# A change to a kernel

A Trainium2 kernel in raw Bass. Each change is traced through the code before it is run; then its result is given, and at the end why.

## The inputs

From the reference program:

~~~python
kernel_name = 'mk_conv_attn_hybrid_d2_conv_nchw512_r4_aa1917'
~~~

The reference program's inputs, by name, type and shape:

~~~text
x: float32 [4, 128, 16, 16]
L0_conv_wf: float32 [32, 128]
L0_conv_bf: float32 [32]
L0_conv_gf: float32 [32]
L0_conv_betaf: float32 [32]
L0_conv_mf: float32 [32]
L0_conv_vf: float32 [32]
L0_conv_wg: float32 [32, 128]
L0_conv_bg: float32 [32]
L0_conv_gg: float32 [32]
L0_conv_betag: float32 [32]
L0_conv_mg: float32 [32]
L0_conv_vg: float32 [32]
L0_conv_wh: float32 [32, 128]
L0_conv_bh: float32 [32]
L0_conv_wv: float32 [128, 32]
L0_conv_bv: float32 [128]
L1_attn_Wk: float32 [128, 128]
L1_attn_bk: float32 [128]
L1_attn_Wq: float32 [128, 128]
L1_attn_bq: float32 [128]
L1_attn_Wv: float32 [128, 128]
L1_attn_bv: float32 [128]
L1_ffn_Wg: float32 [128, 8]
L1_ffn_W1: float32 [8, 128, 512]
L1_ffn_W2: float32 [8, 512, 128]
~~~

## The kernel

This version passes the check below. Parts that the changes do not touch are left out, as marked.

~~~python
import concourse.bass as bass
from concourse import mybir
from contextlib import ExitStack
def conv_attention_moe_kernel(
    nc: bass.Bass,
    x: bass.AP,
    wf: bass.AP, bf: bass.AP, gf: bass.AP, betaf: bass.AP, mf: bass.AP, vf: bass.AP,
    wg: bass.AP, bg: bass.AP, gg: bass.AP, betag: bass.AP, mg: bass.AP, vg: bass.AP,
    wh: bass.AP, bh: bass.AP, wv: bass.AP, bv: bass.AP,
    Wk: bass.AP, bk: bass.AP, Wq: bass.AP, bq: bass.AP, Wv: bass.AP, bvalue: bass.AP,
    Wgate: bass.AP, W1: bass.AP, W2: bass.AP,
    out: bass.AP,
):
    fp32 = mybir.dt.float32
    fp16 = mybir.dt.float16
# ... lines 16 to 21 left out
    B, C, H, W = x.shape
    N = H * W
    P = 128
    A = N // P
    T = B * A
    MID = wf.shape[0]
    E, _, F = W1.shape
    FC = F // P
    NH = 2
# ... lines 31 to 37 stand in the diff
    TOPS = 8
    BN_EPS = 1e-5
    LN_EPS = 1e-5
    NEG = -1e30
    XS = 16.0
    WS = 256.0
# ... lines 44 to 54 stand in the diff
    GS = 256.0
# ... lines 56 to 61 stand in the diff
    def half(h):
# ... lines 63 to 88 stand in the diff
        branches_high:3 rec0:0 attention_low:0 max0:2 max0:3 rec0:1 add0:0 stats0:0 aggr0:0
        add0:1 stats0:1 rec0:2 aggr0:1 norm0:0 rec0:3 value_bias_low:0 norm0:1 normT_copy:0
# ... lines 91 to 105 stand in the diff
            step, k = word.split(":")
            yield step, int(k)
    ctx = ExitStack()
    with ctx:
        def sb(name, shape, dt=fp32):
            return ctx.enter_context(nc.sbuf_tensor(name, shape, dt))
        def sb_in(place, name, shape, dt=fp32):
            return place.enter_context(nc.sbuf_tensor(name, shape, dt))
        def sem(name):
            return ctx.enter_context(nc.semaphore(name))
# ... lines 116 to 137 left out
        ident = sb("ident", [P, P])
# ... lines 139 to 177 left out
        rec1 = sb("rec1", [P, T])
        prob1 = sb("prob1", [P, B, LW])
        t1 = sb("t1", [P, T, P])
        st1 = sb("st1", [P, T, 6])
        mv1 = sb("mv1", [P, T, 2])
# ... lines 183 to 189 stand in the diff
        gap = sb("gap", [P, T, 1])
        tanh = sb("tanh", [P, T, 1])
        g = sb("g", [P, 2, T])
        gw = sb("gw", [P, 2, T, E])
        gate = sb("gate", [P, T, E])
        oh = sb("oh", [P, 2, T, E])
        chosen = sb("chosen", [P, ST, E], fp16)
        whole = sb("whole", [P, E])
        before = sb("before", [P, E + 1, E])
        fill = sb("fill", [P, E + 1, E])
        first = sb("first", [P, E + 1])
# ... lines 201 to 223 left out
        slot_gate = sb("slot_gate", [P, NB])
        row_half = rows[:, :, 0:LEAD + P].bitcast(fp16)
        row_z = row_half[:, :, META:META + 2 * P]
        row_meta = rows[:, :, LEAD + P:LEAD + ROW]
        picked = sb("picked", [P, GB, 2])
        W1f = sb("W1f", [P, E, F])
# ... lines 230 to 235 stand in the diff
            xl = sb_in(attention, "xl", [P, B, N], fp16)
            fg = sb_in(attention, "fg", [MK, 2, 2, N])
# ... lines 238 to 240 left out
        with ExitStack() as experts:
            xg = sb_in(experts, "xg", [P, NB - GB, ROW])
            pick = sb_in(experts, "pick", [P, PR, SN], fp16)
            xz = sb_in(experts, "xz", [P, 2, 2 * P], fp16)
# ... lines 245 to 250 stand in the diff
        slot_z = xg[:, :, 0:P].bitcast(fp16)
        slot_meta = xg[:, :, P:ROW]
        bank = [ctx.enter_context(nc.psum_tensor(f"bank{i}", [P, 512], fp32)) for i in range(8)]
        pS = pPT = pU = pYT = pKQ = pL = pR = pZ = bank[0:4]
        pV = [bank[4], bank[5], bank[4], bank[5]]
# ... lines 256 to 273 stand in the diff
        bn_in = sem("bn_in")
# ... lines 275 to 279 left out
        w_in = [sem(f"w_in{e}") for e in range(E)]
# ... lines 281 to 350 left out
        zT_done = sem("zT_done")
# ... lines 352 to 360 left out
        zT_ready = sem("zT_ready")
        rows_high_ready = sem("rows_high_ready")
        rows_low_ready = sem("rows_low_ready")
# ... lines 364 to 368 left out
        chosen_ready = sem("chosen_ready")
# ... lines 370 to 373 left out
        gate_row_ready = sem("gate_row_ready")
# ... lines 375 to 380 stand in the diff
        row_ready = sem("row_ready")
        slot_at_ready = sem("slot_at_ready")
        meta_ready = sem("meta_ready")
# ... lines 384 to 391 left out
        outl_ready = sem("outl_ready")
        sum_done = sem("sum_done")
        total_ready = sem("total_ready")
        total_dve = sem("total_dve")
        dense_ready = sem("dense_ready")
        w1h_ready = sem("w1h_ready")
        w1l_ready = sem("w1l_ready")
        ws_ready = sem("ws_ready")
        wl_pool = sem("wl_pool")
        up_done = sem("up_done")
        hid_ready = sem("hid_ready")
        down_done = sem("down_done")
# ... lines 404 to 413 stand in the diff
            return picked[:, n, 0:1] if n < GB else slot_meta[:, n - GB, 0:1]
        def w1_low(e):
            return (wl_pool, e + 1) if e < POOL_WEIGHTS else (w1l_ready, e - POOL_WEIGHTS + 1)
# ... lines 417 to 421 left out
        def _(sync):
# ... lines 423 to 436 left out
            for e in range(E):
                sync.dma_start(W1f[:, e, :], W1[e, :, :]).then_inc(w_in[e], 16)
                sync.dma_start(W2f[:, e, :].rearrange("p (c d) -> p c d", c=FC),
                               W2[e, :, :].rearrange("(c p) d -> p c d", p=P)).then_inc(w_in[e], 16)
            sync.wait_ge(zero_row_set, 1)
            sync.dma_start(rows_dram.rearrange("(n p) c -> p n c", p=P)[:, GB:NB, :],
                           zero_row[:, :].unsqueeze(1).broadcast_to([P, NB - GB, ROW])).then_inc(zeros_out, 16)
            sync.wait_ge(scattered, 16 * 2 * ST)
            for q in range(len(LOADS)):
                r = slice(sum(LOADS[:q]), sum(LOADS[:q + 1]))
# ... lines 447 to 460 stand in the diff
            pool.memset(ident[:, :], 0.0).then_inc(zero_set, 1)
# ... lines 462 to 521 left out
            def rstd(b, mv, ve, rs, mv_ready, ve_ready, rs_ready):
                r = slice(A * b, A * b + A)
                pool.wait_ge(mv_ready, b + 1)
                pool.tensor_scalar(ve[:, r], mv[:, r, 1], LN_EPS, None, ALU.add).then_inc(ve_ready, 1)
# ... lines 526 to 529 left out
            def residual(b):
                r = slice(A * b, A * b + A)
                pool.wait_ge(y_ready, b + 1)
# ... lines 533 to 545 stand in the diff
                pool.wait_ge(zeros_out, 16)
# ... lines 547 to 551 left out
            def branches_low(b):
                pool.wait_ge(fgh_ready, b + 1)
                for w, r in ((0, 2), (1, 1)):
                    q = slice(r * MID, (r + 1) * MID)
                    last = pool.tensor_tensor(fg3[q, b, w, :], fg[q, b % 2, w, :], fg3[q, b, w, :],
                                              ALU.subtract)
                last.then_inc(fg3_ready, 1)
# ... lines 559 to 566 stand in the diff
                pool.tensor_tensor(W1l[:, e, :], W1f[:, e, :], W1h[:, e, :], ALU.subtract).then_inc(wl_pool, 1)
            steps = {"weights_scale": weights_scale, "first_weights_low": first_weights_low,
                     "branches_low": branches_low, "bn_pow": bn_pow, "rstd0": rstd_0,
                     "residual": residual, "rstd1": rstd_1, "slot_constants": slot_constants, "first_constants": first_constants, "scatter": scatter,
# ... lines 571 to 576 stand in the diff
            def tokens_high(h):
                act.wait_ge(x_in[h], 16)
                act.activation(xh[:, half(h), :], xT[:, half(h), :], ACT.Copy).then_inc(xh_ready, 1)
            def attention_high(_):
                act.wait_ge(attnw_in, ATTNW_IN)
                act.activation(awh[:, :], aw[:, :], ACT.Copy, scale=WS).then_inc(awh_ready, 1)
            def value_bias_high(_):
                act.wait_ge(bias_row_in, 32)
                act.activation(value_bias[:, :], bvalue_rows[:, :], ACT.Copy,
                               scale=WS).then_inc(value_bias_h_ready, 1)
# ... lines 587 to 591 left out
            def branch_copy(h):
                r = slice(h * HT, (h + 1) * HT)
                act.wait_ge(hv_done, h + 1)
                act.activation(hv[:, r, :].rearrange("p t n -> p (t n)"), pHV[h][:, :], ACT.Copy,
                               scale=1.0 / WS).then_inc(hv_ready, 1)
# ... lines 597 to 615 left out
            def norm_high(b):
                act.wait_ge(yT_done, b + 1)
                act.activation(yTh[:, b, :], pYT[b][:, 0:N], ACT.Copy, scale=XS).then_inc(yTh_ready, 1)
            def keys_copy(b):
                act.wait_ge(kq_done, b + 1)
                act.activation(kT[:, b, :], pKQ[b][:, 0:N], ACT.Identity,
                               scale=1.0 / (XS * WS), bias=bias_cols[:, 0:1]).then_inc(kq_ready, 1)
                act.activation(qT[:, b, :], pKQ[b][:, N:2 * N], ACT.Identity,
                               scale=1.0 / (XS * WS), bias=bias_cols[:, 1:2]).then_inc(kq_ready, 1)
            def exp_1(b):
                act.wait_ge(nmax1_ready, A * (b + 1))
                for a in range(A):
                    i = A * b + a
# ... lines 629 to 634 stand in the diff
            def rows_high(b):
                r = sorted_tiles(b)
                act.wait_ge(z_ready, b + 1)
                act.activation(row_z[:, r, 0:P], z[:, DT + r.start:DT + r.stop, :],
                               ACT.Copy).then_inc(rows_high_ready, 1)
            def tanhs(_):
# ... lines 641 to 655 stand in the diff
                act.activation(outh[:, n % YR, :], pDN[n % 2][:, 0:P], ACT.Copy,
                               scale=slot_gate[:, n:n + 1]).then_inc(outh_ready, 1)
            def total_copy():
                act.wait_ge(sum_done, NB)
                act.activation(total[:, 2 * N:3 * N], bank[3][:, 0:N], ACT.Copy).then_inc(total_ready, 1)
                act.activation(total[:, 3 * N:4 * N], bank[3][:, N:2 * N], ACT.Copy).then_inc(total_ready, 1)
            def weights(e):
                if e < POOL_WEIGHTS:
                    act.wait_ge(ws_ready, e + 1)
                else:
# ... lines 666 to 678 stand in the diff
                    act.wait_ge(turn_done, n - 1)
                act.activation(xz[:, n % 2, :], pGET[:, META:META + 2 * P], ACT.Copy).then_inc(xz_ready, 1)
            steps = {"tokens_high": tokens_high, "branch_copy": branch_copy, "tokens_copy": tokens_copy,
# ... lines 682 to 688 stand in the diff
                block(n)
            for n in range(NB - 2, NB):
# ... lines 691 to 693 left out
        def _(dve):
# ... lines 695 to 814 left out
            def scale_values(b):
# ... lines 816 to 822 left out
            def add_1(b):
                dve.wait_ge(r_done, b + 1)
                dve.wait_ge(ty_ready, b + 1)
                dve.tensor_tensor(t1[:, A * b:A * b + A, :].rearrange("p a n -> p (a n)"),
                                  pR[b][:, 0:A * P],
                                  ty[:, A * b:A * b + A, :].rearrange("p a n -> p (a n)"),
                                  ALU.add).then_inc(t1_ready, 1)
# ... lines 830 to 835 left out
            def top_two(k):
                r = ROUTED[k]
                dve.wait_ge(rt_done, k + 1)
                for i in range(r.start, r.stop):
                    dve.max(top[:, i, :], pRT[k][:, (i - r.start) * E:(i - r.start + 1) * E]).then_inc(top_ready, 1)
                dve.wait_ge(top_ready, r.stop)
# ... lines 842 to 848 stand in the diff
                index = topi[:, :, 0:2].rearrange("p t k -> p k t").unsqueeze(3).broadcast_to([P, 2, T, E])
                lane = iota_e[:, :].unsqueeze(1).unsqueeze(1).broadcast_to([P, 2, T, E])
                dve.wait_ge(iota_set, 1)
                dve.tensor_tensor(oh[:, :, :, :], index, lane, ALU.is_equal).then_inc(oh_ready, 1)
                dve.wait_ge(oh_ready, 1)
                dve.tensor_tensor(chosen[:, :, :], oh[:, 0, DT:T, :], oh[:, 1, DT:T, :],
                                  ALU.add).then_inc(chosen_ready, 1)
            def gates(_):
# ... lines 857 to 865 stand in the diff
                                  ALU.mult).then_inc(gw_ready, 1)
                dve.wait_ge(gw_ready, 1)
                dve.tensor_tensor(gate[:, :, :], gw[:, 0, :, :], gw[:, 1, :, :], ALU.add).then_inc(gate_ready, 1)
                dve.wait_ge(gate_ready, 1)
                dve.wait_ge(token_set, 2)
                dve.tensor_scalar(row_half[:, :, 1:1 + E], gate[:, DT:T, :], GS, None,
                                  ALU.mult).then_inc(gate_row_ready, 1)
                dve.wait_ge(gate_row_ready, 1)
                dve.scalar_tensor_tensor(out=row_half[:, :, 2 + E:2 + 2 * E], in0=gate[:, DT:T, :], scalar=GS,
                                         in1=row_half[:, :, 1:1 + E], op0=ALU.mult,
# ... lines 876 to 887 stand in the diff
                if n >= PR:
# ... lines 889 to 893 left out
            def gathered(n):
# ... lines 895 to 897 left out
                dve.tensor_reduce(picked[:, n, :], parts[:, 0:2 + n:1 + n, :], AX.X, ALU.add).then_inc(picked_ready, 1)
# ... lines 899 to 901 left out
            def first_slots(_):
# ... lines 903 to 916 left out
            def slots(_):
# ... lines 918 to 932 left out
            def blocks(_):
# ... lines 934 to 938 left out
                with nc.allow_low_precision(reason="counts of at most E - 1"):
                    dve.tensor_reduce(block_row[:, :], passed[:, :, :], AX.X, ALU.add).then_inc(row_ready, 1)
            def slot_gates(_):
# ... lines 942 to 946 left out
                dve.tensor_tensor(more[:, :], second[:, :], slot_meta[:, :, 2], ALU.mult).then_inc(slot_step, 1)
                dve.wait_ge(slot_step, 11)
                dve.tensor_tensor(slot_gate[:, GB:NB], more[:, :], slot_meta[:, :, 1],
                                  ALU.add).then_inc(slot_gate_ready, 1)
# ... lines 951 to 960 stand in the diff
                    dve.wait_ge(sum_done, n - GR + 1)
# ... lines 962 to 973 stand in the diff
                if n + 1 < GB:
                    turn_copy(n + 1)
# ... lines 976 to 981 left out
                spread_tokens(n)
# ... lines 983 to 1009 stand in the diff
                     "fold_prepare": fold_prepare, "fold_copy": fold_copy,
                     "max0": max_0, "rec0": rec_0, "add0": add_0,
                     "stats0": stats_0, "aggr0": aggr_0, "norm0": norm_0, "normT_copy": normT_copy,
                     "max1": max_1, "rec1": rec_1,
                     "scale_values": scale_values, "add1": add_1, "stats1": stats_1, "aggr1": aggr_1,
# ... lines 1015 to 1021 stand in the diff
                block(n)
            for n in range(NB - 2, NB):
# ... lines 1024 to 1026 left out
        def _(pe):
# ... lines 1028 to 1129 left out
            def values(b):
# ... lines 1131 to 1139 left out
            def logits(b):
# ... lines 1141 to 1150 left out
            def read(b):
# ... lines 1152 to 1157 left out
            def finalT(b):
# ... lines 1159 to 1162 left out
                last.then_inc(zT_done, 1)
            def route(k):
                pe.wait_ge(attnw_in, ATTNW_IN)
                pe.wait_ge(vals_ready, B)
                r = ROUTED[k]
                pe.wait_ge(zT_ready, r.stop // A)
# ... lines 1169 to 1171 left out
                last.then_inc(rt_done, 1)
# ... lines 1173 to 1179 stand in the diff
                    last = pe.matmul(o[:, i + 1:ST + 1, :], all_ones[:, :],
                                     chosen[:, i:i + 1, :].broadcast_to([P, ST - i, E]),
                                     start=False, stop=(i == ST - 1), skip_group_check=True)
                last.then_inc(places_done, 1)
# ... lines 1184 to 1189 stand in the diff
            expert = {n: n for n in range(E)}
            def experts_of(q):
                pe.wait_ge(row_ready, 1)
                _, values = nc.values_load_multi_w_load_instructions(
# ... lines 1194 to 1197 left out
            def turn(n):
# ... lines 1199 to 1206 left out
                else:
                    pe.wait_ge(xg_in[load_of(n)], 16)
                    if n == GB:
                        pe.wait_ge(xz_ready, GB)
                        pe.wait_ge(picked_ready, GB)
                    else:
                        pe.wait_ge(zg_ready, n - 1)
                    rows_of = slot_z[:, n - GB, :]
# ... lines 1215 to 1243 stand in the diff
                    pe.wait_ge(rows_high_ready, B)
                    pe.wait_ge(rows_low_ready, B)
                    pe.wait_ge(gate_row_ready, 2)
                    pe.wait_ge(topi_ready, T - A)
                else:
                    pe.wait_ge(xz_ready, n)
# ... lines 1250 to 1255 left out
            def up_block(n):
                e = expert[n]
# ... lines 1258 to 1264 stand in the diff
                    pe.matmul(o, W1h[:, e, ch], zg[:, n % XR, 0:P], start=True, stop=False)
                    pe.matmul(o, W1h[:, e, ch], zg[:, n % XR, P:2 * P], start=False, stop=False)
                    last = pe.matmul(o, W1l[:, e, ch], zg[:, n % XR, 0:P], start=False, stop=True)
# ... lines 1268 to 1278 stand in the diff
                pe.wait_ge(spread_ready, n + 1)
# ... lines 1280 to 1284 left out
            def block(n):
# ... lines 1286 to 1291 stand in the diff
                    turn(n + 2)
# ... lines 1293 to 1298 left out
            steps = {"convsT": convsT, "convs": convs, "bnT": bnT, "foldT": foldT, "fold": fold_convs,
# ... lines 1300 to 1306 stand in the diff
            for n in range(NB):
# ... lines 1308 to 1337 left out
~~~

## The check

Each version is built for the chip and then run in the instruction-level simulator with its race detector on. The run must end, and the outputs must be finite and agree with the reference within bounds. A version can fail by a data race, a semaphore race, a deadlock, NaN or inf, wrong values, a read of memory that it has not written, or a refusal by the build. The simulator fills memory that was never written with NaN and refuses most reads of bytes that still belong to an earlier tile. The race detector takes semaphore waits and drains, with what follows from them, as order. Queue order serves between TensorE's matmuls and transposes, except in the row-tile case below; on another engine it does not order a compute instruction's write after an earlier compute instruction's read, whatever the distance. It also counts as data races, when nothing orders them, two engines on one PSUM bank and 32-partition quadrant, reads included; two matmuls from different row tiles of one tiling mode into one bank and quadrant; and two Pool instructions in which different Q7 cores both read or both write the same 16 partitions, the cores being counted from each operand's start partition. A wait on an engine's compute instruction covers its earlier compute instructions. Most reads of SBUF or PSUM bytes last written under another tensor's name are refused, padding included.

## Change 1, to the kernel above

~~~diff
--- before.py
+++ after.py
@@ -31,7 +31,7 @@
     HBT = B // NH
     HT = T // NH
     HN = HT * P
-    DT = 1
+    DT = 2
     DN = DT * P
     ST = T - DT
     SN = ST * P
@@ -44,11 +44,11 @@
     x_v = x.rearrange("b c h w -> c b (h w)")
     out_v = out.rearrange("b c h w -> c b (h w)")
     NB = (2 * SN + E * (P - 1)) // P
-    NBR = 16
+    NBR = 12
     assert NB - E < NBR
     S = NB * P
     ROW = P + 4
-    GB = 5
+    GB = 3
     LOADS = (2, 3, 4, 4, 3)
     assert GB + sum(LOADS) == NB
     META = 2 * (E + 1)
@@ -56,6 +56,8 @@
     LEAD = META // 2
     BIG = 1.5 * 2.0 ** 30
     XR, GR, YR, PR = 3, 4, 2, 2
+    UNITS = E * FC
+    LAG = 3
     rows_dram = nc.dram_tensor("rows_dram", [S, ROW], fp32).ap()
     def row(v, n=1):
         return v.rearrange("(a n) -> a n", a=n)
@@ -63,26 +65,29 @@
         return slice(h * HBT, (h + 1) * HBT)
     HB = 4
     LOW = 32
-    POOL_WEIGHTS = 3
-    SCALED_FIRST = 2
+    POOL_WEIGHTS = 2
+    W2_ORDER = tuple(range(GB, E)) + tuple(range(GB))
     TENSOR_ORDER = """
         tokens:0 convsT:0 bnT:0 convs:0 convs:1 convs:2 foldT:0 convs:3 scores:0 fold:0
         scores:1 tokens:1 probsT:0 branch:0 scores:2 probsT:1 scores:3 mix:0 mix:1 probsT:2
         branch:1 probsT:3 normT:0 mix:2 normT:1 mix:3 keys:0 values:0 keys:1 logits:0
         normT:2 values:1 logits:1 normT:3 keys:2 values:2 read:0 logits:2 keys:3 read:1
-        values:3 logits:3 finalT:0 read:2 dense_up:0 finalT:1 read:3 dense_up:1 dense_down:0 finalT:2
-        dense_up:2 finalT:3 route:0 route:1 dense_down:1 dense_up:3 places:0 dense_down:2 dense_up:4
-        dense_down:3 dense_up:5 residual:0 dense_down:4 gather:0 dense_up:6 dense_down:5 turn:0 dense_up:7
-        gather:1 dense_down:6 dense_down:7"""
+        values:3 logits:3 finalT:0 read:2 finalT:1 read:3 unit:0 route:0 unit:1 unit:2 finalT:2
+        unit:3 finalT:3 route:1 unit:4 route:2 unit:5 unit:6 places:0 unit:7 unit:8 unit:9 unit:10
+        unit:11 unit:12 unit:13 unit:14 unit:15 unit:16 unit:17 unit:18 unit:19 unit:20 residual:0
+        unit:21 unit:22 unit:23 unit:24 unit:25 gather:0 unit:26 unit:27 unit:28 turn:0 unit:29
+        gather:1 unit:30 unit:31"""
     SCALAR_ORDER = """
         tokens_high:0 tokens_high:1 relus:0 relus:1 relus:2 tokens_copy:0 relus:3 exp0:0
         tokens_copy:1 attention_high:0 exp0:1 probsT_copy:0 branch_copy:0 probsT_copy:1
         exp0:2 exp0:3 probsT_copy:2 branch_copy:1 value_bias_high:0 probsT_copy:3
         norm_high:0 norm_high:1 keys_copy:0 keys_copy:1 weights:0 norm_high:2 exp1:0
-        norm_high:3 keys_copy:2 exp1:1 weights:1 keys_copy:3 exp1:2 turned_copy:0 exp1:3 dense:0
-        turned_copy:1 rows_high:0 rows_high:1 dense:1 turned_copy:2 rows_high:2 turned_copy:3 rows_high:3
-        dense:2 tanh:0 dense:3 dense:4 weights:2 dense:5 weights:3 gathered:0 dense:6 weights:4
-        dense:7 gathered:1 weights:5"""
+        norm_high:3 keys_copy:2 exp1:1 weights:1 keys_copy:3 exp1:2 weights:2 exp1:3 final_copy:0
+        turned_copy:0 turned_copy:1 unit:0 rows_high:1 unit:1 unit:2 turned_copy:2 rows_high:2 unit:3
+        turned_copy:3 rows_high:3 unit:4 unit:5 unit:6 weights:3 unit:7 tanh:0 unit:8 unit:9 weights:4
+        unit:10 unit:11 unit:12 weights:5 unit:13 unit:14 unit:15 weights:6 unit:16 unit:17
+        unit:18 weights:7 unit:19 unit:20 unit:21 unit:22 down_weights:3 unit:23 unit:24 unit:25
+        gathered:0 unit:26 down_weights:4 unit:27 unit:28 unit:29 gathered:1 unit:30 unit:31 down_weights:5"""
     VECTOR_ORDER = """
         convs_copy:0 tokens_split:0 bn_copy:0 bn_fold:0 tokens_split:1 branches_high:0
         branches_high:1 fold_prepare:0 branches_high:2 max0:0 fold_copy:0 max0:1
@@ -91,15 +96,17 @@
         add0:2 stats0:2 normT_copy:1 aggr0:2 add0:3 stats0:3 aggr0:3 norm0:2 max1:0 norm0:3
         normT_copy:2 rec1:0 scale_values:0 max1:1 normT_copy:3 add1:0 rec1:1 scale_values:1
         stats1:0 max1:2 aggr1:0 add1:1 stats1:1 aggr1:1 rec1:2 norm1:0 max1:3 scale_values:2
-        norm1:1 rec1:3 scale_values:3 add1:2 stats1:2 aggr1:2 add1:3 stats1:3 aggr1:3
-        norm1:2 norm1:3 top_two:0 top_two:1 chosen:0 gates:0 gate_rows:0 places:0 first_slots:0 pick:0 slots:0
-        pick:1 gathered:0 blocks:0 turn_copy:0 weights_low:3 gate_output:0 gathered:1 weights_low:4"""
+        norm1:1 tokens_low:0 rec1:3 scale_values:3 add1:2 stats1:2 aggr1:2 add1:3 stats1:3 aggr1:3
+        norm1:2 norm1:3 weights_low:2 top_two:0 top_two:1 top_two:2 chosen:0 weights_low:3 gates:0
+        places:0 first_slots:0 slots:0 gate_rows:0 weights_low:4 gate_output:0 blocks:0 pick:0
+        weights_low:5 pick:1 gate_output:2 weights_low:6 weights_low:7 gate_output:4
+        gathered:0 down_weights_low:3 turn_copy:0 gathered:1 down_weights_low:4"""
     GPSIMD_ORDER = """
         bn_pow:0 branches_low:0 branches_low:1 branches_low:2 branches_low:3 first_constants:0
         rstd0:0 rstd0:1 weights_scale:0 rstd0:2 rstd0:3 residual:0 residual:1 weights_scale:1
         slot_constants:0 first_weights_low:0 rstd1:0 rstd1:1 residual:2 residual:3 first_weights_low:1
-        rstd1:2 rstd1:3 rows_low:0 rows_low:1 rows_low:2 rows_low:3 weights_scale:2 first_weights_low:2
-        scatter:0 scatter:1 scatter:2 scatter:3 scatter:4 scatter:5 scatter:6"""
+        rstd1:2 rstd1:3 rows_low:1 rows_low:2 rows_low:3 scatter:0 scatter:1 scatter:2 scatter:3
+        scatter:4 scatter:5"""
     WARM_UP = 4
     def in_order(order):
         for word in order.split():
@@ -183,7 +190,9 @@
         ve1 = sb("ve1", [P, T])
         rstd1 = sb("rstd1", [P, T])
         z = sb("z", [P, T, P])
-        acc = sb("acc", [P, P])
+        acc = sb("acc", [P, DT, P])
+        zh = sb("zh", [P, DN], fp16)
+        zl = sb("zl", [P, DN], fp16)
         zT = sb("zT", [P, T * P])
         top = sb("top", [P, T, TOPS])
         topi = sb("topi", [P, T, TOPS], u32)
@@ -230,6 +239,9 @@
         W2f = sb("W2f", [P, E, F])
         W1h = sb("W1h", [P, E, F], fp16)
         W1l = sb("W1l", [P, E, F], fp16)
+        W2hl = sb("W2hl", [P, E, FC, 2, P], fp16)
+        hidh = sb("hidh", [P, HB, FC * P], fp16)
+        hidl = sb("hidl", [P, HB, FC * P], fp16)
         with ExitStack() as attention:
             xT = sb_in(attention, "xT", [P, B, N])
             xh = sb_in(attention, "xh", [P, B, N], fp16)
@@ -245,6 +257,7 @@
             zg = sb_in(experts, "zg", [P, XR, 2 * P], fp16)
             spread = sb_in(experts, "spread", [P, GR, SN], fp16)
             outh = sb_in(experts, "outh", [P, YR, P], fp16)
+            rest = sb_in(experts, "rest", [P, YR, P])
             outl = sb_in(experts, "outl", [P, YR, P], fp16)
             total = sb_in(experts, "total", [P, T * P])
             hid = sb_in(experts, "hid", [P, HB, FC * P])
@@ -256,18 +269,18 @@
         pFG = bank[0:4]
         pX = [bank[5], bank[4]]
         pHV = [bank[6], bank[6]]
-        pRT = [bank[5], bank[4]]
+        pRT = [bank[5], bank[2], bank[4]]
         pWF, pBN, pWV, pFOLD = bank[2], bank[3], bank[4], bank[6]
         pWARM = bank[7]
         pUP = [bank[0], bank[1]]
         pDN = [bank[6], bank[7]]
-        S2 = 3
+        S2 = ST - 4
         pSUM = [bank[2][:, i * P:(i + 1) * P] for i in range(S2)] + \
                [bank[3][:, i * P:(i + 1) * P] for i in range(ST - S2)]
         pSUMS = ((bank[2][:, 0:S2 * P], slice(0, S2 * P)), (bank[3][:, 0:(ST - S2) * P], slice(S2 * P, SN)))
         pGET = bank[5]
         pTURN = [bank[4], bank[5]]
-        ROUTED = (slice(0, T - A), slice(T - A, T))
+        ROUTED = (slice(0, T - 2 * A), slice(T - 2 * A, T - A), slice(T - A, T))
         PLACES = slice(A * E, (A + ST + 1) * E)
         x_in = [sem(f"x_in{h}") for h in range(NH)]
         wfg_in = sem("wfg_in")
@@ -375,6 +388,14 @@
         pick_ready = sem("pick_ready")
         gather_done = sem("gather_done")
         xz_ready = sem("xz_ready")
+        zh_ready = sem("zh_ready")
+        zl_ready = sem("zl_ready")
+        w2h_ready = sem("w2h_ready")
+        w2l_ready = sem("w2l_ready")
+        high_ready = sem("high_ready")
+        low_pool = sem("low_pool")
+        low_dve = sem("low_dve")
+        rest_ready = sem("rest_ready")
         picked_ready = sem("picked_ready")
         block_gate_ready = sem("block_gate_ready")
         slot_step = sem("slot_step")
@@ -404,10 +425,15 @@
         acc_added = sem("acc_added")
         out_stored = sem("out_stored")
         block = ctx.enter_context(nc.Block())
+        def low_block(n):
+            return (low_pool if n % 2 else low_dve), len(range(GB + (n - GB) % 2, n + 1, 2))
+        def dense_out(e):
+            return pDN[e // 2 % 2][:, e % 2 * DN:(e % 2 + 1) * DN]
         def load_of(n):
             return next(q for q in range(len(LOADS)) if n - GB < sum(LOADS[:q + 1]))
         def sorted_tiles(b):
             return slice(max(A * b, DT) - DT, A * (b + 1) - DT)
+        SB0 = DT // A
         def turn_bank(n):
             return pTURN[0] if n < GB else pTURN[(n - GB + 1) % 2]
         def token_of(n):
@@ -447,14 +473,15 @@
                 sync.dma_start(xg[:, r, :], rows_dram.rearrange("(n p) c -> p n c", p=P)[:, GB + r.start:GB + r.stop, :]
                                ).then_inc(xg_in[q], 16)
             sync.wait_ge(dense_ready, 1)
-            sync.dma_start(out_v[:, 0, 0:P], total[:, 0:P]).then_inc(out_stored, 16)
+            sync.dma_start(out_v[:, 0, 0:DN], total[:, 0:DN]).then_inc(out_stored, 16)
             sync.wait_ge(total_dve, 1)
-            sync.dma_start(out_v[:, 0, P:N], total[:, P:N]).then_inc(out_stored, 16)
+            if DN < N:
+                sync.dma_start(out_v[:, 0, DN:N], total[:, DN:N]).then_inc(out_stored, 16)
             sync.dma_start(out_v[:, 1, :], total[:, N:2 * N]).then_inc(out_stored, 16)
             for k in range(2):
                 sync.wait_ge(total_ready, k + 1)
                 sync.dma_start(out_v[:, 2 + k, :], total[:, (2 + k) * N:(3 + k) * N]).then_inc(out_stored, 16)
-            sync.wait_ge(out_stored, 16 * 5)
+            sync.wait_ge(out_stored, 16 * (5 if DN < N else 4))
         @block.gpsimd
         def _(pool):
             pool.memset(warm_b[:, :], 0.0).then_inc(warm_set, 1)
@@ -533,13 +560,19 @@
                 pool.tensor_tensor(ty[:, r, :], t0[:, r, :], y[:, r, :], ALU.add).then_inc(ty_ready, 1)
             def rstd_1(b):
                 rstd(b, mv1, ve1, rstd1, mv1_ready, ve1_ready, rstd1_ready)
+            def block_low(n):
+                if n % 2:
+                    pool.wait_ge(hid_ready, UNITS + n + 1)
+                    pool.wait_ge(down_done, UNITS + n - HB + 1)
+                    pool.tensor_tensor(hidl[:, n % HB, :], hid[:, n % HB, :], hidh[:, n % HB, :],
+                                       ALU.subtract).then_inc(low_pool, 1)
             def rows_low(b):
                 r = sorted_tiles(b)
-                pool.wait_ge(rows_high_ready, b + 1)
+                pool.wait_ge(rows_high_ready, b - SB0 + 1)
                 pool.tensor_tensor(row_z[:, r, P:2 * P], z[:, DT + r.start:DT + r.stop, :], row_z[:, r, 0:P],
                                    ALU.subtract).then_inc(rows_low_ready, 1)
             def scatter(i):
-                pool.wait_ge(rows_low_ready, (DT + i) // A + 1)
+                pool.wait_ge(rows_low_ready, (DT + i) // A - SB0 + 1)
                 pool.wait_ge(token_set, 2)
                 pool.wait_ge(meta_ready, 3)
                 pool.wait_ge(slot_at_ready, 1)
@@ -559,8 +592,6 @@
                 pool.wait_ge(fg3_ready, b + 1)
             def weights_scale(e):
                 pool.wait_ge(w_in[e], 32)
-                if e >= SCALED_FIRST:
-                    pool.wait_ge(up_done, e + 1)
                 pool.tensor_scalar(W1f[:, e, :], W1f[:, e, :], WS, None, ALU.mult).then_inc(ws_ready, 1)
             def first_weights_low(e):
                 pool.wait_ge(w1h_ready, e + 1)
@@ -571,6 +602,8 @@
                      "rows_low": rows_low}
             for step, k in in_order(GPSIMD_ORDER):
                 steps[step](k)
+            for n in range(GB, NB):
+                block_low(n)
         @block.scalar
         def _(act):
             act.dma_start(wg_s[:, :], wg).then_inc(wfg_in, 16)
@@ -629,6 +662,13 @@
                     lo, hi = (0, N) if a == 0 else (N, LW)
                     act.activation(prob1[:, b, lo:hi], pL[b][:, lo:hi], ACT.Exp,
                                    bias=nmax1[:, i:i + 1], accum_out=sum1[:, i:i + 1]).then_inc(prob1_ready, 1)
+            def final_copy(_):
+                act.wait_ge(zT_done, 1)
+                act.activation(zh[:, :], pZ[0][:, 0:DN], ACT.Copy, scale=XS).then_inc(zh_ready, 1)
+            def down_weights(e):
+                act.wait_ge(w_in[e], 32)
+                act.activation(W2hl[:, e, :, 0, :], W2f[:, e, :].rearrange("p (c d) -> p c d", c=FC), ACT.Copy,
+                               scale=WS).then_inc(w2h_ready, 1)
             def turned_copy(b):
                 act.wait_ge(zT_done, b + 1)
                 act.activation(zT[:, b * N:(b + 1) * N], pZ[b][:, 0:N], ACT.Copy).then_inc(zT_ready, 1)
@@ -641,15 +681,20 @@
                 act.wait_ge(gap_ready, 1)
                 act.activation(tanh[:, :, :], gap[:, :, :], ACT.Tanh, scale=0.5).then_inc(tanh_ready, 1)
             def block(n):
-                hidden(E + n, 1.0 / WS)
+                act.wait_ge(up_done, UNITS + n + 1)
+                act.wait_ge(down_done, UNITS + n - HB + 1)
+                if n >= GB:
+                    act.activation(hidh[:, n % HB, :], pUP[n % 2][:, :], ACT.Silu,
+                                   scale=1.0 / WS).then_inc(high_ready, 1)
+                act.activation(hid[:, n % HB, :], pUP[n % 2][:, :], ACT.Silu, scale=1.0 / WS).then_inc(hid_ready, 1)
                 if n + 2 < GB:
                     gathered(n + 2)
                 if n >= 2:
                     out_high(n - 2)
-                if n + 6 < E:
-                    weights(n + 6)
+                if n + 3 < E:
+                    down_weights(W2_ORDER[n + 3])
             def out_high(n):
-                act.wait_ge(down_done, E + n + 1)
+                act.wait_ge(down_done, UNITS + n + 1)
                 act.wait_ge(*((block_gate_ready, n + 1) if n < GB else (slot_gate_ready, 1)))
                 if n >= YR:
                     act.wait_ge(sum_done, n - YR + 1)
@@ -666,13 +711,12 @@
                     act.wait_ge(w_in[e], 32)
                 act.activation(W1h[:, e, :], W1f[:, e, :], ACT.Copy,
                                scale=1.0 if e < POOL_WEIGHTS else WS).then_inc(w1h_ready, 1)
-            def hidden(u, scale):
-                act.wait_ge(up_done, u + 1)
-                if u >= HB:
-                    act.wait_ge(down_done, u - HB + 1)
-                act.activation(hid[:, u % HB, :], pUP[u % 2][:, :], ACT.Silu, scale=scale).then_inc(hid_ready, 1)
-            def dense(e):
-                hidden(e, 1.0 / WS if e < SCALED_FIRST else 1.0)
+            def unit(n):
+                act.wait_ge(up_done, n + 1)
+                if n >= HB:
+                    act.wait_ge(down_done, n - HB + 1)
+                act.activation(hid[:, n % HB, 0:DN], pUP[n % 2][:, 0:DN], ACT.Silu,
+                               scale=1.0 / (XS * WS)).then_inc(hid_ready, 1)
             def gathered(n):
                 act.wait_ge(gather_done, n + 1)
                 if n >= 2:
@@ -682,7 +726,8 @@
                      "attention_high": attention_high, "value_bias_high": value_bias_high, "norm_high": norm_high,
                      "relus": relus, "exp0": exp_0, "probsT_copy": probsT_copy, "keys_copy": keys_copy,
                      "exp1": exp_1, "turned_copy": turned_copy, "rows_high": rows_high, "tanh": tanhs,
-                     "weights": weights, "dense": dense, "gathered": gathered}
+                     "weights": weights, "unit": unit, "final_copy": final_copy, "down_weights": down_weights,
+                     "gathered": gathered}
             for step, k in in_order(SCALAR_ORDER):
                 steps[step](k)
             for n in range(NB):
@@ -842,7 +887,7 @@
                 for i in range(r.start, r.stop):
                     dve.max_index(topi[:, i, :], top[:, i, :],
                                   pRT[k][:, (i - r.start) * E:(i - r.start + 1) * E]).then_inc(topi_ready, 1)
-                if k == 1:
+                if k == len(ROUTED) - 1:
                     dve.tensor_tensor(gap[:, :, :], top[:, :, 1:2], top[:, :, 0:1], ALU.subtract).then_inc(gap_ready, 1)
             def chosen_experts(_):
                 dve.wait_ge(topi_ready, T)
@@ -857,9 +902,10 @@
                 dve.wait_ge(tanh_ready, 1)
                 dve.tensor_scalar(g[:, 0, :], tanh[:, :, 0], -0.5, 0.5, ALU.mult, ALU.add).then_inc(g_ready, 1)
                 dve.tensor_scalar(g[:, 1, :], tanh[:, :, 0], 0.5, 0.5, ALU.mult, ALU.add).then_inc(g_ready, 1)
-                dve.tensor_scalar(row_meta[:, :, 1], tanh[:, DT:T, 0], -0.5, 0.5, ALU.mult,
+                dve.tensor_scalar(row_meta[:, :, 1], tanh[:, DT:T, 0], -0.5 / WS, 0.5 / WS, ALU.mult,
                                   ALU.add).then_inc(meta_ready, 1)
-                dve.tensor_copy(row_meta[:, :, 2], tanh[:, DT:T, 0]).then_inc(meta_ready, 1)
+                dve.tensor_scalar(row_meta[:, :, 2], tanh[:, DT:T, 0], 1.0 / WS, None,
+                                  ALU.mult).then_inc(meta_ready, 1)
             def gate_rows(_):
                 dve.wait_ge(g_ready, 2)
                 dve.tensor_tensor(gw[:, :, :, :], oh[:, :, :, :], g[:, :, :].unsqueeze(3).broadcast_to([P, 2, T, E]),
@@ -876,12 +922,23 @@
                                          op1=ALU.subtract).then_inc(gate_row_ready, 1)
             def places(_):
                 dve.wait_ge(places_done, 1)
-                o = pRT[1][:, PLACES].rearrange("p (t e) -> p t e", e=E)
+                o = pRT[2][:, PLACES].rearrange("p (t e) -> p t e", e=E)
                 dve.scalar_tensor_tensor(out=rank[:, :, :], in0=o[:, 0:ST, :], scalar=1.0, in1=chosen[:, :, :],
                                          op0=ALU.add, op1=ALU.mult).then_inc(rank_ready, 1)
                 dve.tensor_scalar(whole[:, :], o[:, ST, :], float(P), P / 2 - 0.5 - P, ALU.max,
                                   ALU.add).then_inc(counts_read, 1)
                 dve.wait_ge(rank_ready, 1)
+            def tokens_low(_):
+                dve.wait_ge(zh_ready, 1)
+                dve.wait_ge(zT_ready, 1)
+                dve.scalar_tensor_tensor(out=zl[:, :], in0=pZ[0][:, 0:DN], scalar=XS, in1=zh[:, :],
+                                         op0=ALU.mult, op1=ALU.subtract).then_inc(zl_ready, 1)
+            def down_weights_low(e):
+                dve.wait_ge(w2h_ready, W2_ORDER.index(e) + 1)
+                dve.scalar_tensor_tensor(out=W2hl[:, e, :, 1, :],
+                                         in0=W2f[:, e, :].rearrange("p (c d) -> p c d", c=FC), scalar=WS,
+                                         in1=W2hl[:, e, :, 0, :], op0=ALU.mult,
+                                         op1=ALU.subtract).then_inc(w2l_ready, 1)
             def pick_slots(n):
                 dve.wait_ge(rank_ready, 1)
                 dve.wait_ge(slots_set, 7)
@@ -951,10 +1008,10 @@
             def turn_copy(n):
                 dve.wait_ge(turn_done, n + 1)
                 if n >= XR:
-                    dve.wait_ge(up_done, E + n - XR + 1)
+                    dve.wait_ge(up_done, UNITS + n - XR + 1)
                 dve.tensor_copy(zg[:, n % XR, :], turn_bank(n)[:, 0:2 * P]).then_inc(zg_ready, 1)
             def dense_copy(n):
-                dve.tensor_copy(total[:, 0:P], turn_bank(n)[:, 2 * P:3 * P]).then_inc(dense_ready, 1)
+                dve.tensor_copy(total[:, 0:DN], turn_bank(n)[:, 2 * P:2 * P + DN]).then_inc(dense_ready, 1)
             def spread_tokens(n):
                 dve.wait_ge(*((picked_ready, n + 1) if n < GB else (xg_in[load_of(n)], 16)))
                 if n >= GR:
@@ -962,12 +1019,22 @@
                 dve.tensor_scalar(spread[:, n % GR, :], token_row[:, :], token_of(n), None,
                                   ALU.is_equal).then_inc(spread_ready, 1)
             def out_low(n):
+                gate_of = slot_gate[:, n:n + 1]
                 dve.wait_ge(outh_ready, n + 1)
                 if n >= YR:
                     dve.wait_ge(sum_done, n - YR + 1)
-                dve.scalar_tensor_tensor(out=outl[:, n % YR, :], in0=pDN[n % 2][:, 0:P], scalar=slot_gate[:, n:n + 1],
+                if n < GB:
+                    dve.scalar_tensor_tensor(out=outl[:, n % YR, :], in0=pDN[n % 2][:, 0:P], scalar=gate_of,
+                                             in1=outh[:, n % YR, :], op0=ALU.mult,
+                                             op1=ALU.subtract).then_inc(outl_ready, 1)
+                    return
+                dve.scalar_tensor_tensor(out=rest[:, n % YR, :], in0=pDN[n % 2][:, 0:P], scalar=gate_of,
                                          in1=outh[:, n % YR, :], op0=ALU.mult,
-                                         op1=ALU.subtract).then_inc(outl_ready, 1)
+                                         op1=ALU.subtract).then_inc(rest_ready, 1)
+                dve.wait_ge(rest_ready, n - GB + 1)
+                dve.scalar_tensor_tensor(out=outl[:, n % YR, :], in0=pDN[n % 2][:, P:2 * P], scalar=gate_of,
+                                         in1=rest[:, n % YR, :], op0=ALU.mult,
+                                         op1=ALU.add).then_inc(outl_ready, 1)
             def block(n):
                 if n + 2 < GB:
                     pick_slots(n + 2)
@@ -983,27 +1050,33 @@
                 if n + 2 < GB:
                     gathered(n + 2)
                 if n == 0:
-                    gate_output(4)
-                if n + 5 < E:
-                    weights_low(n + 5)
+                    gate_output(E - 2)
+                if n >= GB and n % 2 == 0:
+                    dve.wait_ge(hid_ready, UNITS + n + 1)
+                    dve.wait_ge(down_done, UNITS + n - HB + 1)
+                    dve.tensor_tensor(hidl[:, n % HB, :], hid[:, n % HB, :], hidh[:, n % HB, :],
+                                      ALU.subtract).then_inc(low_dve, 1)
                 if n >= 2:
                     out_low(n - 2)
+                if n + 2 < E:
+                    down_weights_low(W2_ORDER[n + 2])
             def total_copy():
                 dve.wait_ge(sum_done, NB)
-                dve.tensor_copy(total[:, P:2 * N], bank[2][:, 0:S2 * P]).then_inc(total_dve, 1)
+                dve.tensor_copy(total[:, DN:2 * N], bank[2][:, 0:S2 * P]).then_inc(total_dve, 1)
             def weights_low(e):
                 dve.wait_ge(w1h_ready, e + 1)
                 dve.scalar_tensor_tensor(out=W1l[:, e, :], in0=W1f[:, e, :], scalar=WS, in1=W1h[:, e, :],
                                          op0=ALU.mult, op1=ALU.subtract).then_inc(w1l_ready, 1)
             def gate_output(first):
-                dve.wait_ge(down_done, first + 4)
+                dve.wait_ge(down_done, (first + 2) * FC)
                 dve.wait_ge(gate_ready, 1)
-                for e in range(first, first + 4):
+                for e in range(first, first + 2):
                     if e:
-                        dve.wait_ge(acc_added, e)
-                    dve.scalar_tensor_tensor(out=acc[:, :], in0=pDN[e // 4][:, e % 4 * P:(e % 4 + 1) * P],
-                                             scalar=gate[:, 0, e:e + 1], in1=acc[:, :] if e else t1[:, 0, :],
-                                             op0=ALU.mult, op1=ALU.add).then_inc(acc_added, 1)
+                        dve.wait_ge(acc_added, DT * e)
+                    for i in range(DT):
+                        dve.scalar_tensor_tensor(out=acc[:, i, :], in0=dense_out(e)[:, i * P:(i + 1) * P],
+                                                 scalar=gate[:, i, e:e + 1], in1=(acc if e else t1)[:, i, :],
+                                                 op0=ALU.mult, op1=ALU.add).then_inc(acc_added, 1)
             steps = {"tokens_split": tokens_split, "value_bias_low": value_bias_low,
                      "attention_low": attention_low, "branches_high": branches_high,
                      "convs_copy": convs_copy, "bn_copy": bn_copy, "bn_fold": bn_fold,
@@ -1015,7 +1088,8 @@
                      "norm1": norm_1, "top_two": top_two, "chosen": chosen_experts, "gates": gates,
                      "gate_rows": gate_rows, "places": places, "pick": pick_slots, "first_slots": first_slots,
                      "slots": slots, "gathered": gathered, "turn_copy": turn_copy, "blocks": blocks,
-                     "gate_output": gate_output, "weights_low": weights_low}
+                     "gate_output": gate_output, "weights_low": weights_low, "tokens_low": tokens_low,
+                     "down_weights_low": down_weights_low}
             for step, k in in_order(VECTOR_ORDER):
                 steps[step](k)
             for n in range(NB):
@@ -1173,7 +1247,7 @@
             def places(_):
                 pe.wait_ge(chosen_ready, 1)
                 pe.wait_ge(slots_set, 7)
-                o = pRT[1][:, PLACES].rearrange("p (t e) -> p t e", e=E)
+                o = pRT[2][:, PLACES].rearrange("p (t e) -> p t e", e=E)
                 pe.matmul(o[:, 0:ST, :], earlier[:, :], chosen[:, :, :], start=True, stop=False,
                           skip_group_check=True)
                 for i in range(ST):
@@ -1184,6 +1258,7 @@
             def residual(_):
                 pe.wait_ge(t1_ready, B)
                 pe.wait_ge(zT_ready, B)
+                pe.wait_ge(chosen_ready, 1)
                 for i in range(ST):
                     pe.matmul(pSUM[i], t1[:, DT + i, :], ident[:, :],
                               start=(i in (0, S2)), stop=False, skip_group_check=True)
@@ -1215,29 +1290,42 @@
                 pe.wait_ge(identh_ready, 1)
                 o = turn_bank(n)
                 if n == GB + 1:
-                    pe.wait_ge(acc_added, E)
-                    pe.transpose(o[:, 2 * P:3 * P], acc[:, :], ident[:, :])
+                    pe.wait_ge(acc_added, DT * E)
+                    for i in range(DT):
+                        pe.transpose(o[:, (2 + i) * P:(3 + i) * P], acc[:, i, :], ident[:, :])
                 elif n == GB + 3:
                     pe.wait_ge(dense_ready, 1)
                 pe.matmul(o[:, 0:P], rows_of[:, 0:P], identh[:, :], start=True, stop=True)
                 pe.matmul(o[:, P:2 * P], rows_of[:, P:2 * P], identh[:, :], start=True,
                           stop=True).then_inc(turn_done, 1)
-            def dense_up(e):
-                if e < SCALED_FIRST:
-                    pe.wait_ge(ws_ready, e + 1)
-                pe.wait_ge(w_in[e], 32)
-                pe.wait_ge(zT_ready, e % 2 + 1)
-                if e >= 2:
-                    pe.wait_ge(hid_ready, e - 1)
-                for c in range(FC):
-                    last = pe.matmul(pUP[e % 2][:, c * P:(c + 1) * P], W1f[:, e, c * P:(c + 1) * P], zT[:, 0:P],
-                                     start=True, stop=True)
-                last.then_inc(up_done, 1)
-            def dense_down(e):
-                pe.wait_ge(hid_ready, e + 1)
-                for c in range(FC):
-                    last = pe.matmul(pDN[e // 4][:, e % 4 * P:(e % 4 + 1) * P], hid[:, e % HB, c * P:(c + 1) * P],
-                                     W2f[:, e, c * P:(c + 1) * P], start=(c == 0), stop=(c == FC - 1))
+            def unit(n):
+                e, c = n // FC, n % FC
+                if n == 0:
+                    pe.wait_ge(zl_ready, 1)
+                if c == 0:
+                    pe.wait_ge(*w1_low(e))
+                if n >= 2:
+                    pe.wait_ge(hid_ready, n - 1)
+                else:
+                    pe.wait_ge(zT_ready, n + 1)
+                ch = slice(c * P, (c + 1) * P)
+                o = pUP[n % 2][:, 0:DN]
+                pe.matmul(o, W1h[:, e, ch], zh[:, :], start=True, stop=False)
+                pe.matmul(o, W1h[:, e, ch], zl[:, :], start=False, stop=False)
+                pe.matmul(o, W1l[:, e, ch], zh[:, :], start=False, stop=True).then_inc(up_done, 1)
+                if n >= LAG:
+                    down(n - LAG)
+            def down(n):
+                e, c = n // FC, n % FC
+                if c == 0 and e >= 4 and e % 2 == 0:
+                    pe.wait_ge(acc_added, DT * (e - 2))
+                pe.wait_ge(hid_ready, n + 1)
+                o = dense_out(e)
+                for i in range(DT):
+                    t = slice(i * P, (i + 1) * P)
+                    last = pe.matmul(o[:, t], hid[:, n % HB, t], W2f[:, e, c * P:(c + 1) * P],
+                                     start=(c == 0 and i == 0), stop=(c == FC - 1 and i == DT - 1),
+                                     skip_group_check=True)
                 last.then_inc(down_done, 1)
             def gather(n):
                 if n == 0:
@@ -1258,7 +1346,7 @@
                 if n < E:
                     pe.wait_ge(*w1_low(n))
                 pe.wait_ge(zg_ready, n + 1)
-                pe.wait_ge(hid_ready, E + n - 1)
+                pe.wait_ge(hid_ready, UNITS + n - 1)
                 for c in range(FC):
                     ch = slice(c * P, (c + 1) * P)
                     o = pUP[n % 2][:, ch]
@@ -1268,11 +1356,24 @@
                 last.then_inc(up_done, 1)
             def down_block(n):
                 e = expert[n]
-                pe.wait_ge(*((outl_ready, n - 1) if n >= 2 else (acc_added, 4 * (n + 1))))
-                pe.wait_ge(hid_ready, E + n + 1)
+                o = pDN[n % 2]
+                pe.wait_ge(*((outl_ready, n - 1) if n >= 2 else (acc_added, DT * (E - 2 + 2 * n))))
+                if n < GB:
+                    pe.wait_ge(hid_ready, UNITS + n + 1)
+                    for c in range(FC):
+                        last = pe.matmul(o[:, 0:P], hid[:, n % HB, c * P:(c + 1) * P],
+                                         W2f[:, e, c * P:(c + 1) * P], start=(c == 0), stop=(c == FC - 1))
+                    last.then_inc(down_done, 1)
+                    return
+                pe.wait_ge(w2l_ready, W2_ORDER.index(n) + 1 if n < E else E)
+                pe.wait_ge(high_ready, n - GB + 1)
                 for c in range(FC):
-                    last = pe.matmul(pDN[n % 2][:, 0:P], hid[:, (E + n) % HB, c * P:(c + 1) * P],
-                                     W2f[:, e, c * P:(c + 1) * P], start=(c == 0), stop=(c == FC - 1))
+                    pe.matmul(o[:, 0:2 * P].rearrange("p (k d) -> p k d", k=2), hidh[:, n % HB, c * P:(c + 1) * P],
+                              W2hl[:, e, c, :, :], start=(c == 0), stop=False, skip_group_check=True)
+                pe.wait_ge(*low_block(n))
+                for c in range(FC):
+                    last = pe.matmul(o[:, 0:P], hidl[:, n % HB, c * P:(c + 1) * P], W2hl[:, e, c, 0, :],
+                                     start=False, stop=(c == FC - 1), skip_group_check=True)
                 last.then_inc(down_done, 1)
             def add_back(n):
                 pe.wait_ge(outl_ready, n + 1)
@@ -1286,6 +1387,9 @@
                 if n >= E - 2 and (n - E + 2) % 4 == 0 and (n - E + 2) // 4 < NBR // 4:
                     experts_of((n - E + 2) // 4)
                 up_block(n)
+                if n == 0:
+                    for u in range(UNITS - LAG, UNITS):
+                        down(u)
                 if n + 1 < GB:
                     turn(n + 1)
                 if GB <= n + 2 < NB:
@@ -1300,7 +1404,7 @@
                      "tokens": tokens, "branch": branch, "scores": scores, "probsT": probsT, "mix": mix,
                      "normT": normT, "keys": keys, "values": values, "logits": logits,
                      "read": read, "finalT": finalT, "route": route, "places": places, "residual": residual,
-                     "dense_up": dense_up, "dense_down": dense_down, "gather": gather, "turn": turn}
+                     "unit": unit, "gather": gather, "turn": turn}
             warm_up(WARM_UP)
             for step, k in in_order(TENSOR_ORDER):
                 steps[step](k)
~~~

### Trace

**Step 1. Inventory, in the diff's order.**
- DT 1→2, so DN, ST and SN change. NBR 16→12, GB 5→3. UNITS and LAG are new.
- POOL_WEIGHTS 3→2, SCALED_FIRST is gone, W2_ORDER is new, and all four step orders are rewritten.
- SBUF: acc gains DT tiles; zh, zl, W2hl, hidh, hidl and rest are new.
- PSUM: pRT becomes banks 5, 2, 4. S2 = ST-4. ROUTED has three parts.
- Eight new semaphores; helpers low_block, dense_out and SB0.
- Sync: output stores by DN. Pool: block_low, rows_low and scatter waits shifted by SB0, weights_scale wait dropped.
- Scalar: final_copy, down_weights, unit, and a block writing hidh and hid.
- Vector: row_meta scaled by 1/WS, tokens_low, down_weights_low, two-part out_low, hidl on even blocks, gate_output in pairs.
- Tensor: places on pRT[2], residual wait, two dense transposes, unit/down, down_block over W2hl.

**Step 2. Sizes.** `total[:, 3 * N:4 * N]`, `bank[3][:, N:2 * N]` and the old steps `rows_high:0` to `rows_high:3` fit B=4, N=256, A=2, T=8, E=8, FC=4. Then ST=6 and SN=768, and NB=(1536+1016)//128=19. GB+16=19 holds, and so does 11<12. UNITS=32.

**Step 3. Output and sums.** S2=2, so bank 2 holds two tiles and bank 3 four. `total[:, DN:2 * N]` is 256 columns from `bank[2][:, 0:S2 * P]`, and the shapes agree. DN=N skips one store; four remain, and the final wait is 16·4. These close.

**Step 4. Routing banks.** Does route:1 overwrite live data in bank 2? pZ[2] is there and turned_copy:2 reads it. `pe.wait_ge(zT_ready, r.stop // A)` gives 3 for r.stop=6, after that read. Residual later writes bank 2 while Vector might still read pRT[1]; the new `pe.wait_ge(chosen_ready, 1)` follows `dve.wait_ge(topi_ready, T)`. PLACES is columns 16 to 72 of bank 4, behind route:2's 16 columns. The order holds.

**Step 5. Dense units.** Unit 0 writes bank 0, read by final_copy, turned_copy:0 and tokens_low. tokens_low waits for zh_ready and zT_ready, and unit 0 waits for zl_ready, so all three reads are done. Unit 1 waits zT_ready 2. Unit 2 waits hid_ready 1, and unit 31 waits hid_ready 30, which frees bank 1 after unit 29. On Scalar, unit 4 waits down_done 1; down(0) was issued in Tensor's unit 3. Slots are n%4.
The scale is XS·WS in and 1/(XS·WS) out. w1_low(0) and w1_low(1) are wl_pool 1 and 2; w1_low(2) is w1l_ready 1, made by weights_low:2. No gap here.

**Step 6. Dense accumulation.** down writes bank 6 for experts 0 and 1, bank 7 for 2 and 3, then repeats. For expert 1 the start at c=0, i=0 clears the whole bank's bits. Expert 0 is then complete, and the Trainium skill's PSUM page says that bits are cleared, not data. Its i=1 half with start=False meets clear bits and overwrites. Expert 4 waits acc_added 4, expert 6 waits 8, down_block(0) waits 12 and down_block(1) waits 16. gate_output(e) waits DT·e before reading acc. The accumulation is sound.

**Step 7. Start-up order.** Can tokens_low block read:3 for ever? tokens_low needs final_copy and turned_copy:0, which need finalT:0; Tensor issues that ahead of read:3. Scalar's exp1:3 needs max1:3, which Vector issues before tokens_low. There is no cycle.

**Step 8. Rows.** sorted_tiles(0) would be slice(0, 0), so step 0 has been removed. SCALAR_ORDER now has rows_high:1, rows_high:2 and rows_high:3. Each is one activation with `.then_inc(rows_high_ready, 1)`, so the semaphore ends at 3. GPSIMD_ORDER has rows_low:1, :2 and :3, each `.then_inc(rows_low_ready, 1)`, ending at 3.
Pool's waits were shifted: `pool.wait_ge(rows_high_ready, b - SB0 + 1)` asks 1, 2, 3. scatter:0 asks (2+0)//2-1+1=1 and scatter:5 asks 7//2-1+1=3. Those can all be met.

**Step 9. Are there other waiters on these two semaphores?** Tensor's gather, under `if n == 0:`, keeps lines outside every hunk: `pe.wait_ge(rows_high_ready, B)` and `pe.wait_ge(rows_low_ready, B)`. B is `x.shape[0]`, 4. TENSOR_ORDER reaches gather:0 after unit:25, and the semaphore stands at 3. Could a fourth increment come later? Scalar's trailing blocks call gathered, out_high, down_weights and total copies, not rows_high; Pool's trailing loop calls block_low, which raises low_pool. No printed line adds one. Some lines are left out, but the old orders had exactly four steps for the four counts. Tensor halts at gather:0.

**Step 10. What the halt takes with it.** Tensor's queue is in order, so unit:26 is never issued. Scalar issues unit:25, then gathered:0, which waits gather_done 1 and stays. Vector's gate_output:4 waits down_done 24; down(22) ran in unit:25, so down_done is 23. Vector stops too. Nothing returns to raise rows_high_ready.

**Step 11. Remaining places.** w2l_ready for n=3 is index 0 plus 1, and for n≥8 it is 8. low_block(3) is low_pool 1 and low_block(4) is low_dve 1, matching odd blocks on Pool and even ones on Vector. hidh and hidl slots are guarded by down_done UNITS+n-3. In out_low the read of rest follows `dve.wait_ge(rest_ready, n - GB + 1)`; its reuse follows sum_done n-1. With meta divided by WS the W2hl scale cancels, while blocks below GB use W2f and the picked gate.
The new buffers add about 27 KiB (W2hl 16384, hidh and hidl 8192 together). The whole total cannot be formed because declarations are left out, and nothing printed points to an overflow.

**Step 12. Weighing.** The one certain fault is the pair of waits in gather(0), asking 4 of semaphores that reach 3 on every schedule. No race or bad value was found ahead of it; a space refusal is possible but unsupported. The forecast is a hang at gather:0.

Verdict before the run: it deadlocks (chance of passing: 4 in 100).

### Result

The version deadlocked.

~~~text
DeadlockException: Deadlock detected!
simulate(): machine quiescent with 6 timeline(s) still parked — deadlock:
  Core 0: PE is stuck at I-1886 (EventSemaphore, just before kernel.py:1341): rows_high_ready (Sem198) is 3 and must be >= 4. Everything found on this core that adds to it has run; ACT I-440 (Activation, kernel.py:678) is the last in program order.
  Core 0: ACT is stuck at I-522 (Activation, kernel.py:724): gather_done (Sem212) is 0 and must be >= 1. PE I-1893 (Matmult, kernel.py:1341) would add 1, but comes 7 instructions after I-1886, where PE is stuck; 2 more instructions would add to it.
  Core 0: PL is stuck at I-299 (EventSemaphore, just before kernel.py:567): hid_ready (Sem250) is 26 and must be >= 36. ACT I-525 (Activation, kernel.py:718) would add 1, but comes 2 instructions after I-522, where ACT is stuck; 24 more instructions would add to it.
  Core 0: DVE is stuck at I-1054 (EventSemaphore, just before kernel.py:1077): down_done (Sem251) is 23 and must be >= 24. PE I-1900 (Matmult, kernel.py:1326) would add 1, but comes 12 instructions after I-1886, where PE is stuck; 27 more instructions would add to it.
  Core 0: SP is stuck at I-98 (DMACopy, kernel.py:476): dense_ready (Sem244) is 0 and must be >= 1. DVE I-1126 (TensorCopy, kernel.py:1014) would add 1, but comes 44 instructions after I-1054, where DVE is stuck.
~~~

## Trying a fix

Step 9 found this fault. PE stands at rows_high_ready, 3 against B = 4, with no increment left. rows_low_ready has the same slip on the next line, so both waits must subtract SB0, as the Pool waits already do; ACT, PL, DVE and SP only follow.

~~~diff
--- before.py
+++ after.py
@@ -1330,6 +1330,6 @@
             def gather(n):
                 if n == 0:
-                    pe.wait_ge(rows_high_ready, B)
-                    pe.wait_ge(rows_low_ready, B)
+                    pe.wait_ge(rows_high_ready, B - SB0)
+                    pe.wait_ge(rows_low_ready, B - SB0)
                     pe.wait_ge(gate_row_ready, 2)
                     pe.wait_ge(topi_ready, T - A)
~~~

Both waits become 3, which the steps for 1, 2 and 3 reach, and 3 still covers all six sorted tiles. DVE then gets down_done 24 from down(23) in unit:26. No storage or increment is added. The risk is the unrun block loop, with its two-part down_block, hidl and rest; the printed counts there agree, but left-out lines could hide a second fault. Chance of passing: 83 in 100.

The patched version passed the check.

The patch cures the fault: the patched version passed in the simulator (it was not run on a chip), and the later block loop now ends without a race or a wrong value. A count of 3 still orders `gather(0)` behind Scalar's three copies and Pool's three subtractions, so no order and no part of the change is given up. Both waits were mended together; the run does not prove the `rows_low_ready` line alone.

## Why change 1 failed

A wait above the total of its increments never ends. This comes from the code and the message; the Trainium skill's page "Debugging Trainium Hangs" names unsatisfiable semaphore waits among the causes, so a chip would hang too (not run). Before the change, `DT = 1` left a tile in `sorted_tiles(0)`, and four steps per semaphore met a count of `B`.

The trace in hindsight. The forecast was right, and steps 8 and 9 decided it. Step 10's consequences match the message. Step 9 relied partly on left-out lines for the absence of another increment; the message settles that for `rows_high_ready`. Step 11 left the space total open; the first run reached the simulator, so the build accepted it. That run did not settle the orderings after the stop, but the patched version, which differs only in the two waits, passed the check.

To carry over. When a change alters how many times a semaphore is raised, as by dropping steps that would be empty, recount the increments and compare them with every wait on that semaphore on every engine, including waits outside the diff, since shifting some of them does not shift the rest.
